# A change to a kernel

A Trainium2 kernel in raw Bass. Each change is traced through the code before it is run; then its result is given, and at the end why.

## The inputs

From the reference program:

~~~python
kernel_name = 'mk_gps_d1_gnn_r16_05cc9f'
~~~

The reference program's inputs, by name, type and shape:

~~~text
x: float32 [625, 1024]
src: int32 [20625]
dst: int32 [20625]
L0_gnn_W: float32 [1024, 1024]
L0_gnn_a: float32 [1, 2048]
L0_mix_w_qkv: float32 [3072, 1024]
L0_mix_w_out: float32 [1024, 1024]
L0_mix_b_out: float32 [1024]
L0_ffn_router_w: float32 [8, 1024]
L0_ffn_rg: float32 [8, 1024, 4096]
L0_ffn_ru: float32 [8, 1024, 4096]
L0_ffn_rd: float32 [8, 4096, 1024]
L0_ffn_sg: float32 [1024, 8192]
L0_ffn_su: float32 [1024, 8192]
L0_ffn_sd: float32 [8192, 1024]
~~~

## The kernel

This version passes the check below. Parts that the changes do not touch are left out, as marked.

~~~python
from contextlib import ExitStack
import numpy as np
import concourse.bass as bass
from concourse import mybir
F32 = mybir.dt.float32
F32R = mybir.dt.float32r
BF16 = mybir.dt.bfloat16
F16 = mybir.dt.float16
I32 = mybir.dt.int32
U32 = mybir.dt.uint32
ALU = mybir.AluOpType
ACT = mybir.ActivationFunctionType
AXX = mybir.AxisListType.X
DMA_SCRATCH = 4096
LOW_SBUF = DMA_SCRATCH + 128
RESID_AT = 16512
P = 128
N = 625
TP = 125
NT = N // TP
D = 1024
KT = D // P
HALF = 512
E = 8
CAP = int(1.25 * N / E)
GROWS = 112
IR = 4 * D
IS = 8 * D
# ... lines 29 to 47 left out
Q = 4
# ... lines 49 to 53 left out
NPROD = 7
STEPS = E * Q
USED0 = RING + 1
ONE = 1
# ... lines 58 to 78 left out
F_A11, F_S3, F_S2, F_A12, F_S1, F_A22, F_S4 = range(NPROD)
# ... lines 80 to 93 left out
class Order:
    def __init__(self, s, gate, sd, rd, a_bank, seq=tuple(range(NPROD)), banks=BANKS, paired=False, sd_units=2):
# ... lines 96 to 99 left out
        self.x_bank = (A0 + 1, A0 + 1) if sd_units == 4 else (A0, A0 + 1)
# ... lines 101 to 104 left out
        last = {R_A11: F_S1, R_A22: F_A22, R_A12: F_S4, R_A21: F_S4}
# ... lines 106 to 122 left out
    def raw(self, u):
        if self.shared(u):
            i = self.seq[u - self.s]
            return SPARE if self.paired and self.sd_units == 2 and i == F_S2 else self.b0 + FACTOR_RAW[i]
        return self.block(u)
def count(e, q, per_step, n):
    return e * (Q * per_step) + (q * per_step + n)
STEP = Order(s=0, gate=(7, 19), sd=15, rd=27, a_bank=(A0, X0), banks=((X0, X0 + 1, X0 + 2, X0 + 3), (R0, R0 + 1, A0, A0 + 1)),
             paired=True, sd_units=4)
FIRST = Order(s=0, sd=7, gate=(9, 17), rd=25, a_bank=(A0, X0), seq=(F_A11, F_A12, F_S3, F_S2, F_S1, F_A22, F_S4),
              banks=((X0, X0 + 1, X0 + 2, X0 + 3), (R0, R0 + 1, X0 + 3, X0 + 2)), paired=True)
LAST = Order(s=24, gate=(0, 8), sd=31, rd=16, a_bank=(A0, X0))
def build(nc, x, src, dst, W, a, w_qkv, w_out, b_out, router_w, rg, ru, rd, sg, su, sd, out):
    ctx = ExitStack()
    sems = {}
    def sem(name):
        if name not in sems:
            sems[name] = ctx.enter_context(nc.semaphore(name))
        return sems[name]
    cursor = [LOW_SBUF]
    def place(name, shape, dt, at=None):
        size = int(np.prod(shape[1:])) * mybir.dt.size(dt)
        size = (size + 31) // 32 * 32
        off = cursor[0] if at is None else at
        if at is None:
            cursor[0] += size
        return nc.alloc_sbuf_tensor_at(name, shape, dt, offset=off)
# ... lines 150 to 157 left out
    resid = place("resid", [TP, NT, D], F32)
    ident = place("ident", [P, P], F32)
# ... lines 160 to 163 left out
    tok_cur = place("tok_cur", [GROWS, 1], U32)
# ... lines 165 to 182 left out
    early_at = here()
    for i in (0, 1):
        c_hi[i] = place(f"c_hi{i}", [P, 1024], F32R)
        c_lo[i] = place(f"c_lo{i}", [P, 1024], F32R)
    early_end = here()
    y_at = here()
    eout_at = here()
    eout = place("eout", [CAP, D], F32)
    sh_at = here()
    sh_hi = place("sh_hi", [P, 2, NP2], F32R)
    sh_lo_at = here()
    sh_lo = place("sh_lo", [P, 2, NP2], F32R)
    s_gate = place("s_gate", [P, 2, NP2], F32, at=sh_at)
    s_up = place("s_up", [P, 2, NP2], F32, at=sh_lo_at)
    xgT_at = here()
    xgT_hi = place("xgT_hi", [P, KT * CAP], F32R)
# ... lines 199 to 205 stand in the diff
    cursor[0] = raw_at
    C = place("C", [TP, NT, SC, 2], F32)
    a_at = here()
    a_bc = place("a_bc", [TP, 2 * D], F32)
    albc = place("albc", [TP, N], F32)
    assert here() <= shared_at, (here(), shared_at)
    cursor[0] = a_at
    fm = [place(f"fm{i}", [P, HALF], F32) for i in range(2)]
    fe = [place(f"fe{i}", [P, HALF], F32) for i in range(2)]
    assert here() <= a_at + 2 * D * 4
    wl = [place(f"wl{i}", [P, 4 * D], F32, at=shared_at + i * 16384) for i in range(2)]
    cursor[0] = shared_at + 2 * 16384
    al = place("al", [TP, NT, 2], F32)
    rinv = place("rinv", [TP, NT], F32)
    diag_at = here()
    diag = place("diag", [TP, NT, TP], F32)
# ... lines 222 to 224 left out
    b_bc = place("b_bc", [TP, D], F32)
# ... lines 226 to 242 left out
    h = place("h", [TP, NT, D], F32, at=h_at)
    xn = place("xn", [TP, NT, D], F32, at=h_at)
    att = [place(f"att{i}", [TP, D], F32, at=h_at + i * 4 * D) for i in range(2)]
    k_at = here()
    kk = place("kk", [TP, NT, D], F32)
    qT = place("qT", [P, PAIRS, NP2], F32, at=k_at)
    y = place("y", [TP, NT, D], F32, at=y_at)
    assert h_at <= early_at and early_end <= y_at, (h_at, early_at, early_end, y_at)
    scr = place("scr", [TP, D], F32, at=k_at)
# ... lines 252 to 258 left out
    assert r_h_at <= late_at
# ... lines 260 to 295 left out
    hh_at = [LOW_SBUF + i * 4 * D for i in range(3)] + [b_at, shared_at + 16384 + 4 * CROW]
    h_hi = [place(f"h_hi{i}", [TP, D], F32R, at=at) for i, at in enumerate(hh_at)]
    h_lo = place("h_lo", [TP, NT, D], F32R, at=h_at)
    assert LOW_SBUF + 3 * 4 * D <= RESID_AT and 4 * CROW + 4 * D <= 16384 and 8 * SC <= CROW
    S = [place(f"S{i}", [TP, NT, E // 2, CAP], BF16, at=at) for i, at in enumerate((eout_at, eout_at))]
    assert NT * E // 2 * CAP * 2 <= 4096
    cursor[0] = LOW_SBUF
# ... lines 303 to 311 left out
    last_raw = [raw_at + (((Q - 1) * BLK + b) % RAW) * 4096 for b in range(LAST.b0 - 2, LAST.b0 + 4)]
    freed, factor = last_raw[:2], last_raw[2:]
    got_at = [eout_at, r_h_at, hT_at, xgT_at] + freed + [factor[r] for r in (R_A11, R_A22, R_A21, R_A12)]
    got = [[place(f"got{c}_{t}", [P, D], F32, at=got_at[2 * t + c]) for t in range(NT)] for c in range(2)]
    def rw_half(i):
        return rwT[:, 0:KT * 2 * E].rearrange("p (k two n) -> p k two n", k=KT, two=2)[:, :, i, :]
    PS = [ctx.enter_context(nc.psum_tensor(f"ps{b}", [P, HALF], F32)) for b in range(8)]
    y_rows = nc.dram_tensor("y_rows", [N, D], F32).ap()
    eout_d = nc.dram_tensor("eout_d", [(E + 1) * CAP, D], F32).ap()
    x_t = x.rearrange("(t p) d -> t p d", p=TP)
    out_t = out.rearrange("(t p) d -> t p d", p=TP)
    y_rows_t = y_rows.rearrange("(t p) d -> t p d", p=TP)
# ... lines 324 to 357 left out
        t, half = divmod(j, 2)
# ... lines 359 to 378 left out
    def raw_full(e, q, b):
        return e * (16 * Q * BLK // RAW) + 16 * ((q * BLK + b) // RAW + 1)
# ... lines 381 to 399 left out
    def _(sp):
# ... lines 401 to 405 left out
        for t in range(NT):
            for rows in (slice(0, GROWS), slice(GROWS, TP)):
                sp.dma_start(resid[rows, t, :], x_t[t, rows]).then_inc(sem("x_in"), 16)
# ... lines 409 to 415 left out
        def step(e, q, order=STEP, part=slice(None), before=STEP):
            gate, up = sg_v[e * Q + q], su_v[e * Q + q]
# ... lines 418 to 420 left out
            over = [sd_v[e * Q + q][:, k:k + 1, :] for k in range(2)]
            blocks = {STEP: shared + inner[0:8] + over + inner[8:16] + down, FIRST: shared + over + inner + down,
                      LAST: inner + down + shared + over}[order]
            for b, v in list(enumerate(blocks))[part]:
                if order is FIRST and b == SPARE:
                    sp.wait_ge(sem("lo_done"), count(e, q, U, U + order.at(F_S2) + 1))
# ... lines 427 to 434 left out
        for t in range(NT):
            sp.wait_ge(sem("y_done"), t + 1)
            for rows in (slice(0, GROWS), slice(GROWS, TP)):
                sp.dma_start(y_rows_t[t, rows], y[rows, t, :]).then_inc(sem("y_stored"), 16)
        step(0, 0, FIRST, slice(6, BLK))
        for q in range(1, Q):
            step(0, q, before=FIRST if q == 1 else STEP)
        with sp.Fori(1, E - 1) as e:
            for q in range(Q):
                step(e, q)
        for q in range(Q):
            step(E - 1, q, LAST if q == Q - 1 else STEP)
        SPLIT = (slice(0, GROWS), slice(GROWS, TP))
        for t in range(NT - 1):
            sp.wait_ge(sem("sd_added"), count(E - 1, Q - 1, 2 * NT, 2 * t + 2 + ONE))
            for rows in SPLIT:
                sp.dma_start(out_t[t, rows], resid[rows, t, :]).then_inc(sem("out_stored"), 16)
        for half in range(2):
            c = slice(half * HALF, (half + 1) * HALF)
            sp.wait_ge(sem("sd_added"), count(E - 1, Q - 1, 2 * NT, 2 * (NT - 1) + half + 1 + ONE))
            for rows in SPLIT:
                sp.dma_start(out_t[NT - 1, rows, c], resid[rows, NT - 1, c]).then_inc(sem("out_stored"), 16)
        sp.wait_ge(sem("out_stored"), 2 * 16 * (NT + 1))
    @block.gpsimd
    def _(pool):
# ... lines 460 to 474 left out
        link(nc.gpsimd.affine_select(out=ident[:], in_=ones[:], pattern=[[-1, P]], compare_op=ALU.is_equal,
# ... lines 476 to 482 left out
                            allow_small_or_imprecise_dtypes=True))
        link(nc.gpsimd.iota(iotacap[:], [[1, CAP]], base=0, channel_multiplier=0,
                            allow_small_or_imprecise_dtypes=True))
        link(nc.gpsimd.iota(tok_b[:, :, 0], [[0, NT]], base=0, channel_multiplier=1,
                            allow_small_or_imprecise_dtypes=True))
        link(nc.gpsimd.iota(tok_b[:, :, 1], [[1, NT]], base=0, channel_multiplier=0,
                            allow_small_or_imprecise_dtypes=True))
        nc.gpsimd.memset(rwT[:].bitcast(F32), 0.0).then_inc(sem("const_done"), 1)
        pool.wait_ge(sem("rwT_lo"), 1)
        pool.dma_start(b_bc[:], b_out.partition_broadcast(TP)).then_inc(sem("b_in"), 16)
        pool.wait_ge(sem("b_in"), 16)
        pool.wait_ge(sem("xn_done"), NT)
        for t in range(NT):
            nc.gpsimd.tensor_tensor(resid[:, t, :], resid[:, t, :], b_bc[:], ALU.add).then_inc(sem("biased"), 1)
        pool.wait_ge(sem("agg_ps"), 2 * NT)
# ... lines 498 to 509 stand in the diff
        def turn_over(e):
            pool.wait_ge(sem("rd_added"), e * (2 * Q) + 2)
            pool.dma_start(eout_d[bass.ds(e * CAP, CAP), :], eout[:]).then_inc(sem("eout_stored"), 16)
            pool.wait_ge(sem("eout_stored"), e * 16 + 16)
            pool.sem_inc(sem("turns"), 1)
# ... lines 515 to 526 stand in the diff
        pool.wait_ge(sem("eout_stored"), 16 * (E + 1))
        for t in range(NT):
            for c in range(2):
                if t >= 2:
                    last = (LAST.s - 2, LAST.s - 1, LAST.s + F_S1, LAST.s + F_A22, LAST.s + F_S4,
                            LAST.s + F_S4)[2 * (t - 2) + c]
                    pool.wait_ge(sem("lo_done"), count(E - 1, Q - 1, U, U + last + 1))
                nc.gpsimd.indirect_dma_start(
                    out=got[c][t][:], out_offset=None, in_=eout_d,
                    in_offset=bass.IndirectOffsetOnAxis(ap=pos_u[:, c, t:t + 1], axis=0)).then_inc(
                        sem(f"g_in{c}_{t}"), 16)
    @block.scalar
    def _(act):
        def count_group(gr, between):
            for i, c in enumerate(ACT_CHUNKS):
                col = gr * EG + c
# ... lines 543 to 588 left out
        def factor_hi(e, q, order, i):
# ... lines 590 to 596 left out
            if order is FIRST and i in (F_A22, F_S4):
# ... lines 598 to 615 left out
        for half in range(2):
# ... lines 617 to 653 left out
        for half in range(2):
# ... lines 655 to 680 left out
        factor_hi(0, 0, FIRST, F_A12)
# ... lines 682 to 713 left out
        def step(e, q, order=STEP):
            def hi(u):
                if order.shared(u):
                    return factor_hi(e, q, order, order.seq[u - order.s])
                r = order.raw(u)
                act.wait_ge(raw_sem(q, r), raw_full(e, q, r))
                act.wait_ge(sem("unit_used"), count(e, q, U, u + 1 - RING + USED0))
                if order is STEP and u in (order.sd + 2, order.sd + 3):
                    act.wait_ge(sem("down_sums"), count(e, q, 4, 2 * (u - order.sd - 1)))
                nc.scalar.copy(c_hi[u % RING][:], raw_at_(q, r)[:]).then_inc(
                    sem("hi_done"), 1 + (U - order.units) * (u == order.units - 1))
            def silu_routed(b):
                act.wait_ge(sem("unit_used"), count(e, q, U, order.a_end[b] + USED0))
                act.wait_ge(sem("tlo_done"), count(e, q, 2, ONE))
                nc.scalar.activation(r_h[b][:], PS[order.a_bank[b]][0:CAP, :], ACT.Silu).then_inc(sem("silu_done"), 1)
# ... lines 729 to 733 left out
            def seed(j, n):
                a, c, b, d = order.banks[j]
                to = {TO_B: b, TO_C: c, TO_D: d}[n]
                product_done(j, {TO_B: F_A11, TO_C: F_S2, TO_D: F_S1}[n])
                nc.scalar.copy(PS[to][:, 0:HW], PS[a][:, 0:HW]).then_inc(sem("seeded"), 1)
            def keep_e7(j):
                product_done(j, F_S3)
                nc.scalar.copy(s_up[:, j, 0:HW], PS[order.banks[j][3]][:, 0:HW]).then_inc(sem("seeded"), 1)
            def silu_shared(j, hf):
                product_done(j, (F_A12, F_S4)[hf])
                if order is FIRST and j == 0 and hf == 0:
                    act.wait_ge(sem("y_stored"), 2 * 16 * NT)
                nc.scalar.activation(s_gate[:, j, hf * HW:(hf + 1) * HW], PS[order.banks[j][2 + hf]][:, 0:HW],
                                     ACT.Silu).then_inc(sem("silu_done"), 1)
# ... lines 748 to 754 left out
            def turned_hi(b):
                act.wait_ge(sem("t_done"), count(e, q, 2, b + 1))
                nc.scalar.copy(hT_hi[:, b * 4 * CAP:(b + 1) * 4 * CAP],
                               PS[T_BANK[b]][:, 0:4 * CAP]).then_inc(sem("thi_done"), 1)
            def inner_hi(j):
                act.wait_ge(sem("sh_mult"), count(e, q, 2, j + 1 + ONE))
# ... lines 761 to 764 left out
            def down_seed(n):
                p = n % 2
                act.wait_ge(sem("down_ps"), count(e, q, 16, (D_P1A, D_P1B, D_P6A, D_P6B, D_P5A, D_P5B)[n]))
                if n == 1:
                    act.wait_ge(sem("silu_done"), count(e, q, 6, order.silu_r + 1))
# ... lines 770 to 775 left out
            def last_seed(half):
                act.wait_ge(sem("sd_added"), count(e, q, 2 * NT, ONE))
                act.wait_ge(sem("s_up"), count(e, q, 4, 4 + ONE))
                act.wait_ge(sem("t4_out"), count(e, q, 2, 0))
                act.wait_ge(sem("silu_done"), count(e, q, 6, 1))
                nc.scalar.copy(PS[DOWN_LAST[half]][0:TP, :],
                               resid[:, NT - 1, half * HALF:(half + 1) * HALF]).then_inc(sem("t4_seeded"), 1)
            def last_out(half):
                act.wait_ge(sem("down_ps"), count(e, q, 16, (D_TA, D_TB)[half]))
                nc.scalar.copy(resid[:, NT - 1, half * HALF:(half + 1) * HALF],
                               PS[DOWN_LAST[half]][0:TP, :]).then_inc(sem("t4_out"), 1)
            def routed_out(half):
                act.wait_ge(sem("unit_used"), count(e, q, U, USED0))
                act.wait_ge(sem("eout_clear"), e + (1 if q == 0 else 2))
                nc.scalar.copy(eout[:, half * HALF:(half + 1) * HALF],
                               PS[R0 + half][0:CAP, :]).then_inc(sem("rd_added"), 1)
            def routed_seed(half):
                act.wait_ge(sem("rd_added"), count(e, q, 2, half + 1))
# ... lines 794 to 801 stand in the diff
                for u in range(6):
                    hi(u)
                routed_out(0)
                routed_out(1)
                for u in range(6, 15):
                    hi(u)
                silu_routed(0)
                for u in range(15, 19):
                    hi(u)
                turned_hi(0)
                for u in range(19, 23):
                    hi(u)
                silu_routed(1)
                for u in range(23, 25):
                    hi(u)
                turned_hi(1)
# ... lines 818 to 822 left out
            if order is FIRST:
# ... lines 824 to 839 left out
                hi(4)
                block_hi(T4)
                logits_out(0)
                logits_out(1)
                keep_e7(0)
                hi(5)
                hi(6)
                keep_e7(1)
                softmax_exp()
                seed(0, TO_C)
                seed(1, TO_C)
                hi(7)
                seed(0, TO_D)
                hi(8)
                seed(1, TO_D)
                silu_shared(0, 1)
# ... lines 856 to 863 stand in the diff
                for u in range(23, 27):
                    hi(u)
                turned_hi(0)
                for u in range(27, 31):
                    hi(u)
                silu_routed(1)
                hi(31)
                turned_hi(1)
# ... lines 872 to 893 stand in the diff
            seed(1, TO_C)
            hi(9)
            silu_shared(0, 0)
            silu_shared(1, 0)
            hi(10)
            seed(0, TO_D)
            seed(1, TO_D)
            hi(11)
            hi(12)
            silu_shared(0, 1)
            silu_shared(1, 1)
            hi(13)
            inner_hi(0)
            inner_hi(1)
            hi(14)
            inner_sums_hi()
# ... lines 910 to 918 left out
            down_seed(0)
            down_seed(1)
            last_out(0)
            last_out(1)
            hi(21)
            for n in range(2, 6):
                down_seed(n)
            for u in range(22, 27):
                hi(u)
            if q == 0:
                act.sem_inc(sem("eout_seeded"), 2)
            else:
                routed_seed(0)
                routed_seed(1)
            hi(27)
            hi(28)
            silu_routed(1)
            turned_hi(0)
# ... lines 937 to 942 stand in the diff
        act.sem_inc(sem("h_hi"), 3)
        act.sem_inc(sem("down_seeded"), 6)
        for q in range(Q):
            step(0, q, FIRST if q == 0 else STEP)
        with act.Fori(1, E - 1) as e:
            for q in range(Q):
                step(e, q)
        for q in range(Q):
            step(E - 1, q, LAST if q == Q - 1 else STEP)
    @block.vector
    def _(dve):
        chain = [0]
        def link(ins):
            chain[0] += 1
            ins.then_inc(sem("dve_chain"), 1)
# ... lines 958 to 1043 left out
        def factor_sum(e, q, order, i):
            b11, b21, b22, b12 = [order.b0 + r for r in (R_A11, R_A21, R_A22, R_A12)]
            ra, rc, rd_, rb = [raw_at_(q, b)[:] for b in (b11, b21, b22, b12)]
            if i == F_S3:
# ... lines 1048 to 1050 left out
            elif i == F_S2:
                dve.wait_ge(raw_sem(q, b22), raw_full(e, q, b22))
                dve.wait_ge(sem("lo_done"), count(e, q, U, U + order.s + F_S3 + 1))
                ins = V.tensor_tensor(rc, rd_, rc, ALU.subtract)
            elif i == F_S1:
                dve.wait_ge(sem("sums"), count(e, q, 4, SUM_BEFORE[F_S2]))
                ins = V.tensor_tensor(ra, rc, ra, ALU.add)
            else:
                dve.wait_ge(sem("lo_done"), count(e, q, U, U + order.s + F_A12 + 1))
# ... lines 1060 to 1088 left out
        for t in range(NT):
            for c in range(2):
# ... lines 1091 to 1094 left out
                link(V.tensor_tensor_reduce(out=scr[:], in0=h[:, t, :], in1=a_bc[:, c * D:(c + 1) * D], scale=1.0,
                                            scalar=0.0, op0=ALU.mult, op1=ALU.add, accum_out=al[:, t, c:c + 1]))
            V.tensor_scalar(diag[:, t, :], ident[0:TP, 0:TP], al[:, t, 0:1], None,
# ... lines 1098 to 1106 left out
        def feature_min(n, ps, parts, cols, scale=None):
            if n >= 2:
                dve.wait_ge(sem("fe_done"), n - 1)
            if scale is None:
# ... lines 1111 to 1118 left out
        def k_map(half, t, g, between=None):
# ... lines 1120 to 1125 left out
            if g is not None and t < 4:
# ... lines 1127 to 1252 left out
        factor_lo(0, 0, FIRST, F_A12)
# ... lines 1254 to 1273 left out
        dve.sem_inc(sem("rd_added"), 2)
        for name in ("h_done", "sh_mult", "sh_ready", "s_up", "tlo_done", "sd_added"):
            dve.sem_inc(sem(name), ONE)
# ... lines 1277 to 1368 left out
        def routed_add(used, cleared):
            dve.wait_ge(sem("unit_used"), used)
            dve.wait_ge(sem("eout_clear"), cleared)
            dve.wait_ge(sem("rd_added"), 2 * Q * E)
            for half in range(2):
                r = eout[:, half * HALF:(half + 1) * HALF]
                V.tensor_tensor(r, PS[R0 + half][0:CAP, :], r, ALU.add).then_inc(sem("rd_added"), 1)
        def choice_add(t, c):
            dve.wait_ge(sem(f"g_in{c}_{t}"), 16)
            link(V.scalar_tensor_tensor(out=resid[:, t, :], in0=got[c][t][0:TP, :], scalar=wts[:, c, t:t + 1],
                                        in1=resid[:, t, :], op0=ALU.mult, op1=ALU.add))
        def step(e, q, order=STEP):
            def lo(u):
                if order.shared(u):
                    return factor_lo(e, q, order, order.seq[u - order.s])
                r = order.raw(u)
                dve.wait_ge(sem("hi_done"), count(e, q, U, u + 1))
                V.tensor_tensor(c_lo[u % RING][:], raw_at_(q, r)[:], c_hi[u % RING][:].bitcast(F32),
                                ALU.subtract).then_inc(sem("lo_done"), 1 + (U - order.units) * (u == order.units - 1))
            def sums(i):
                factor_sum(e, q, order, i)
            def factors(between=None, tokens=False):
# ... lines 1391 to 1396 stand in the diff
                lo(order.s + F_S2)
                lo(order.s + F_A12)
                sums(F_S4)
                if between:
# ... lines 1401 to 1408 stand in the diff
                dve.wait_ge(sem("unit_used"), count(e, q, U, order.gate[b] + 8 + USED0))
                V.tensor_tensor(r_h[b][:], PS[order.a_bank[b] + 1][0:CAP, :], r_h[b][:], ALU.mult).then_inc(sem("h_done"), 1)
            def shared_up(j):
                a, c, b, d = order.banks[j]
                if j == 0:
                    dve.wait_ge(sem("s_half"), count(e, q, NPROD, order.at(F_A22) - order.s + 1))
                else:
                    dve.wait_ge(sem("unit_used"), count(e, q, U, order.at(F_A22) + 1 + USED0))
                dve.wait_ge(sem("seeded"), count(e, q, 8, order.seeded(j, TO_D)))
                if order is FIRST and j == 0:
                    dve.wait_ge(sem("y_stored"), 2 * 16 * NT)
                V.tensor_tensor(s_up[:, j, HW:NP2], PS[a][:, 0:HW], s_up[:, j, 0:HW], ALU.add).then_inc(sem("s_up"), 1)
                dve.wait_ge(sem("s_up"), count(e, q, 4, 2 * j + 1 + ONE))
                V.tensor_tensor(s_up[:, j, 0:HW], PS[c][:, 0:HW], s_up[:, j, 0:HW], ALU.add).then_inc(sem("s_up"), 1)
            def shared_mult(j):
                dve.wait_ge(sem("silu_done"), count(e, q, 6, order.silus(j, 1)))
                dve.wait_ge(sem("s_up"), count(e, q, 4, 2 * j + 2 + ONE))
                V.tensor_tensor(s_up[:, j, :], s_up[:, j, :], s_gate[:, j, :], ALU.mult).then_inc(sem("sh_mult"), 1)
            def shared_inner(j):
                shared_mult(j)
                dve.wait_ge(sem("sh_mult"), count(e, q, 2, j + 1 + ONE))
                V.tensor_copy(sh_hi[:, j, :], s_up[:, j, :]).then_inc(sem("sh_hi_done"), 1)
                dve.wait_ge(sem("sh_hi_done"), 2 * (order is LAST) + j + 1)
                V.tensor_tensor(sh_lo[:, j, :], s_up[:, j, :], sh_hi[:, j, :].bitcast(F32),
                                ALU.subtract).then_inc(sem("sh_ready"), 1 + j)
            def inner_sums():
                dve.wait_ge(sem("sh_mult"), count(e, q, 2, 2 + ONE))
# ... lines 1436 to 1458 left out
                V.tensor_tensor(b12, b22, b12, ALU.subtract).then_inc(sem("down_sums"), 1)
                dve.wait_ge(sem("lo_done"), count(e, q, U, U + order.sd + 2))
                dve.wait_ge(sem("down_sums"), count(e, q, 4, 2))
                V.tensor_tensor(b22, b22, b11, ALU.subtract).then_inc(sem("down_sums"), 1)
                dve.wait_ge(sem("down_sums"), count(e, q, 4, 3))
                V.tensor_tensor(b21, b21, b22, ALU.subtract).then_inc(sem("down_sums"), 1)
            def down_add(bank, at, t, half, n=1):
                r = resid[:, t, half * HALF:(half + 1) * HALF]
                dve.wait_ge(sem("down_ps"), count(e, q, 16, at))
                V.tensor_tensor(r, PS[bank][0:TP, :], r, ALU.add).then_inc(sem("sd_added"), n)
            def p7_add(p):
                dve.wait_ge(sem("down_ps"), count(e, q, 16, (D_P7A, D_P7B)[p]))
                V.tensor_tensor(p7[:, p, :], PS[DOWN_D[p]][0:TP, :], p7[:, p, :], ALU.add).then_inc(sem("p7_added"), 1)
            def turned_lo(b):
                s = slice(b * 4 * CAP, (b + 1) * 4 * CAP)
# ... lines 1474 to 1482 stand in the diff
                t, half = divmod(n, 2)
                r = resid[:, t, half * HALF:(half + 1) * HALF]
                dve.wait_ge(sem("sd_done"), 2 * NT * (order is LAST) + n + 1)
                V.tensor_tensor(r, PS[X0 + n % 4][0:TP, :], r, ALU.add).then_inc(sem("sd_added"), 1)
            cleared = e + (1 if q == 0 else 2)
            if order is LAST:
                for u in range(15):
                    lo(u)
                dve.wait_ge(sem("t4_out"), count(e, q, 2, 0))
                for p in range(2):
                    for half in range(2):
                        r = resid[:, 2 * p + 1, half * HALF:(half + 1) * HALF]
                        link(V.tensor_tensor(r, p7[:, p, :], r, ALU.add))
                routed_inner(0)
                for u in range(15, 19):
# ... lines 1498 to 1521 left out
            if order is FIRST:
# ... lines 1523 to 1531 left out
                lo(4)
                block_lo(T4)
                choose()
                lo(5)
                lo(6)
                choose_two()
                lo(7)
                lo(8)
                shared_up(0)
                slots()
                shared_inner(0)
                shared_up(1)
                slot_tokens(1, slice(0, 1))
                shared_inner(1)
                for n in range(0, 8):
                    if n % 2 == 0:
# ... lines 1548 to 1555 stand in the diff
                    lo(u)
                    if u == 14:
                        more_slots(0)
                    if u == 16:
                        slot_tokens(2, slice(1, E // 2))
                        more_slots(1)
                    if u == 20:
                        slot_tokens(3, slice(E // 2, E))
                routed_inner(0)
                for u in range(23, 27):
                    lo(u)
                turned_lo(0)
                for u in range(27, 31):
                    lo(u)
                routed_inner(1)
                lo(31)
                turned_lo(1)
                lo(32)
                return
# ... lines 1575 to 1582 stand in the diff
                    choice_row(1)
            shared_up(0)
            lo(12)
            shared_up(1)
            shared_mult(0)
            shared_mult(1)
            inner_sums()
            lo(13)
            inner_lo(0)
            inner_lo(1)
            lo(14)
            lo(15)
            lo(16)
            down_sums()
            inner_sums_lo()
            lo(17)
# ... lines 1599 to 1603 left out
            p7_add(1)
            lo(21)
            for p in range(2):
                down_add(DOWN_B[p], (D_P2A, D_P2B)[p], 2 * p, 0, 1 if p else 3)
            for p in range(2):
                dve.wait_ge(sem("down_seeded"), count(e, q, 6, 5 + p))
                down_add(DOWN_A[p], (D_P5A, D_P5B)[p], 2 * p + 1, 1)
            lo(22)
            for p in range(2):
                down_add(DOWN_C[p], (D_P4A, D_P4B)[p], 2 * p + 1, 0)
            for p in range(2):
                down_add(DOWN_D[p], (D_P3A, D_P3B)[p], 2 * p, 1)
            for u in range(23, 29):
                lo(u)
            turned_lo(0)
            lo(29)
            routed_inner(1)
            lo(30)
            lo(31)
# ... lines 1623 to 1628 stand in the diff
            step(0, q, FIRST if q == 0 else STEP)
        for e in range(1, E - 1):
            for q in range(Q):
                step(e, q)
        for q in range(Q):
            step(E - 1, q, LAST if q == Q - 1 else STEP)
    @block.tensor
    def _(pe):
        MM = nc.tensor.matmul
        TR = nc.tensor.transpose
        def turn_tokens(n, src_, j):
            if n >= len(fill_banks(n)):
                pe.wait_ge(sem("turned_lo"), n + 1 - len(fill_banks(n)))
            for k in range(4):
                c = (4 * (j % 2) + k) * P
                m = TR(fill_bank(n)[:, k * TP:(k + 1) * TP], src_[:, c:c + P], ident[0:TP, 0:TP])
# ... lines 1645 to 1807 left out
        for j in range(2 * NT):
# ... lines 1809 to 1816 left out
            for k in range(4):
                c = (4 * (j % 2) + k) * P
                m = TR(fill_bank(YT0 + j)[:, k * TP:(k + 1) * TP], y[:, j // 2, c:c + P], ident[0:TP, 0:TP])
# ... lines 1820 to 1836 left out
        def turn_logits():
            pe.wait_ge(sem("lgT_out"), 2)
            for t in range(NT):
                m = TR(PS[LG_BANK][0:TP, t * 2 * E:(t + 1) * 2 * E], lgT[:, t * TP:(t + 1) * TP], ident[0:2 * E, 0:2 * E])
# ... lines 1841 to 1855 left out
        def step(e, q, order=STEP):
# ... lines 1857 to 1877 left out
            def product(j, i):
                a, c, b, d = order.banks[j]
                bank = (a, d, a, b, a, c, d)
                after = {F_S2: TO_B, F_A12: TO_B, F_S1: TO_C, F_A22: TO_C, F_S4: TO_D}
                u = order.at(i)
                t = FACTOR_TOK[i]
                split(u)
                if order is FIRST and j == 0:
                    pe.wait_ge(sem("block_lo"), BLK_LO.index(t) + 1)
                if i == F_S3 and order is FIRST:
                    pe.wait_ge(sem("silu_done"), count(e, q, 6, order.silus(1, 0)))
                elif i == F_S3 and j == 1 and order is LAST:
                    pe.wait_ge(sem("silu_done"), count(e, q, 6, order.silus(0, 1)))
                if i in after:
                    pe.wait_ge(sem("seeded"), count(e, q, 8, order.seeded(j, after[i])))
                for k in range(4):
                    col = slice(k * 256 + j * P, k * 256 + (j + 1) * P)
                    m = three(PS[bank[i]][:, 0:HW], c_hi[u % RING][:, col], c_lo[u % RING][:, col],
                              tok_hi[t][:, k, :], tok_lo[t][:, k, :], k == 0 and i not in after, k == 3,
                              skip=(i in after))
                m.then_inc(sem("unit_used" if j else "s_half"), 1)
            def products(j):
                for i in order.seq:
                    product(j, i)
            def turn_inner(b):
                for k in range(4):
# ... lines 1904 to 1916 stand in the diff
                if n >= 4:
                    pe.wait_ge(sem("sd_added"), count(e, q, 2 * NT, n - 3 + ONE))
                c = slice(half * HALF, (half + 1) * HALF)
                for j in tiles:
                    u = order.sd + j
                    split(u)
                    ts = slice(t * TP, (t + 1) * TP)
                    m = three(PS[X0 + n % 4][0:TP, :], sh_hi[:, j, ts], sh_lo[:, j, ts],
                              c_hi[u % RING][:, c], c_lo[u % RING][:, c], j == 0, j == 1)
                    if n == 2 * NT - 1 and j == 0:
                        m.then_inc(sem("unit_used"), 1)
                if 1 in tiles:
                    m.then_inc(sem("sd_done"), 1)
            def routed_down(k0, k1):
                seeded = order is STEP and q > 0
                for k in range(k0, k1):
                    u = order.rd + k
                    if k == 0 and seeded:
                        pe.wait_ge(sem("eout_seeded"), count(e, q, 2, 2))
                    if k % 4 == 0:
                        pe.wait_ge(sem("tlo_done"), count(e, q, 2, k // 4 + 1 + ONE))
                    split(u)
                    xs = slice(k * CAP, (k + 1) * CAP)
                    for half in range(2):
                        c = slice(half * HALF, (half + 1) * HALF)
                        m = three(PS[R0 + half][0:CAP, :], hT_hi[:, xs], hT_lo[:, xs],
                                  c_hi[u % RING][:, c], c_lo[u % RING][:, c], k == 0 and not seeded, k == 7, skip=seeded)
                    m.then_inc(sem("unit_used"), 1 + (U - order.units) * (u == order.units - 1))
            def down_product(bank, l_hi, l_lo, u, half, first, last=True, added=None):
                c = slice(half * HALF, (half + 1) * HALF)
                return three(PS[bank][0:TP, :], l_hi, l_lo, c_hi[u % RING][:, c], c_lo[u % RING][:, c], first, last,
                             skip=not first if added is None else added)
# ... lines 1949 to 1951 left out
            def shared_down_products():
                s0, s1, s2, s3 = range(order.sd, order.sd + 4)
                done = sem("down_ps")
                def mixed(i, p):
                    return hs_hi[:, i, p, :], hs_lo[:, i, p, :]
                pe.wait_ge(sem("silu_done"), count(e, q, 6, 4))
                pe.wait_ge(sem("sh_ready"), count(e, q, 3, 2 + ONE))
# ... lines 1959 to 1970 left out
                pe.wait_ge(sem("sh_ready"), count(e, q, 3, 3 + ONE))
                for p in range(2):
                    if p == 1:
                        pe.wait_ge(sem("h_done"), count(e, q, 2, 1 + ONE))
# ... lines 1975 to 1990 left out
            if order is LAST:
                pe.wait_ge(sem("tlo_done"), count(e, q, 2, ONE))
                routed_up(0)
                pe.wait_ge(sem("sd_added"), count(e, q, 2 * NT, ONE))
                routed_up(1, (0,))
                pe.wait_ge(sem("h_done"), count(e, q, 2, 1 + ONE))
                turn_inner(0)
                routed_up(1, (1,))
                pe.wait_ge(sem("rd_added"), count(e, q, 2, 2))
                routed_down(0, 2)
                pe.wait_ge(sem("h_done"), count(e, q, 2, 2 + ONE))
                turn_inner(1)
                routed_down(2, 8)
                products(0)
                pe.wait_ge(sem("rd_added"), count(e, q, 2, 4))
                products(1)
                pe.wait_ge(sem("sh_ready"), count(e, q, 3, 1 + ONE))
                for n in range(4):
                    if n >= 2:
                        pe.wait_ge(sem("silu_done"), count(e, q, 6, order.silu_s + n + 1))
                    shared_down(n, (0,))
                pe.wait_ge(sem("sh_ready"), count(e, q, 3, 3 + ONE))
# ... lines 2013 to 2015 left out
            pe.wait_ge(sem("sd_added"), count(e, q, 2 * NT, ONE))
            if order is FIRST:
                pe.wait_ge(sem("rd_added"), count(e, q, 2, 2))
                for i in (F_A11, F_A12):
                    product(0, i)
                    product(1, i)
                logits()
                product(0, F_S3)
                turn_logits()
                product(1, F_S3)
                for i in (F_S2, F_S1):
                    product(0, i)
                    product(1, i)
                product(0, F_A22)
                ranks()
                product(0, F_S4)
                product(1, F_A22)
                product(1, F_S4)
                pe.wait_ge(sem("S_first"), 1)
                slot_tokens(True, range(1))
                pe.wait_ge(sem("sh_ready"), count(e, q, 3, 1 + ONE))
                for n in range(4):
                    if n == 2:
                        pe.wait_ge(sem("silu_done"), count(e, q, 6, order.silus(1, 1)))
                    shared_down(n, (0,))
                pe.wait_ge(sem("sh_ready"), count(e, q, 3, 3 + ONE))
# ... lines 2042 to 2048 stand in the diff
                pe.wait_ge(sem("S_done"), 1)
                slot_tokens(False, range(1, E // 2))
                routed_up(0, (1,))
                pe.wait_ge(sem("S_done"), 2)
                slot_tokens(False, range(E // 2, E))
                pe.wait_ge(sem("sd_added"), count(e, q, 2 * NT, 2 * NT + ONE))
                routed_up(1, (0,))
                pe.wait_ge(sem("h_done"), count(e, q, 2, 1 + ONE))
                turn_inner(0)
                routed_up(1, (1,))
                pe.wait_ge(sem("tok_done"), 3)
                routed_down(0, 2)
                pe.wait_ge(sem("h_done"), count(e, q, 2, 2 + ONE))
                turn_inner(1)
# ... lines 2063 to 2089 stand in the diff
            pe.wait_ge(sem("silu_done"), count(e, q, 6, order.silus(1, 1)))
            routed_up(0, (1,))
            shared_down_products()
            pe.wait_ge(sem("sd_added"), count(e, q, 2 * NT, 5 + ONE))
            routed_up(1, (0,))
            pe.wait_ge(sem("h_done"), count(e, q, 2, 1 + ONE))
            pe.wait_ge(sem("sd_added"), count(e, q, 2 * NT, 2 * NT + ONE))
            turn_inner(0)
            routed_up(1, (1,))
# ... lines 2099 to 2105 stand in the diff
        for e in range(1, E - 1):
            for q in range(Q):
                step(e, q)
        for q in range(Q):
            step(E - 1, q, LAST if q == Q - 1 else STEP)
    ctx.close()
_INS = ["x", "src", "dst", "L0_gnn_W", "L0_gnn_a", "L0_mix_w_qkv", "L0_mix_w_out", "L0_mix_b_out",
        "L0_ffn_router_w", "L0_ffn_rg", "L0_ffn_ru", "L0_ffn_rd", "L0_ffn_sg", "L0_ffn_su", "L0_ffn_sd"]
def laid_out(name, v):
    if name in ("L0_mix_w_qkv", "L0_mix_w_out"):
        return v.T
    if name == "L0_ffn_router_w":
        return v.T.reshape(KT, P, E).transpose(1, 0, 2).reshape(P, KT * E)
    return v
def kernel(**inputs):
    import numpy as _np
# ... lines 2122 to 2130 left out
    res = nc.dram_tensor("out_0", (N, D), _mybir.dt.float32, kind="ExternalOutput").ap()
# ... lines 2132 to 2134 left out
~~~

## The check

Each version is built for the chip and then run in the instruction-level simulator with its race detector on. The run must end, and the outputs must be finite and agree with the reference within bounds. A version can fail by a data race, a semaphore race, a deadlock, NaN or inf, wrong values, a read of memory that it has not written, or a refusal by the build. The simulator fills memory that was never written with NaN and refuses most reads of bytes that still belong to an earlier tile.

## Change 1, to the kernel above

~~~diff
--- before.py
+++ after.py
@@ -199,7 +199,8 @@
     xgT_lo = place("xgT_lo", [P, KT * CAP], F32R)
     r_h_at = here()
     r_h = [place(f"r_h{i}", [CAP, HALF], F32) for i in range(2)]
-    xg = place("xg", [GROWS, D], F32, at=r_h_at)
+    xg_first = place("xg_first", [GROWS, D], F32, at=r_h_at)
+    xg = place("xg", [GROWS, D], F32, at=LOW_SBUF)
     assert here() <= 229344, here()
     shared_at = raw_at + 24576
     conv_at = shared_at + 2 * 4 * KT * NP2
@@ -498,12 +499,12 @@
         link(nc.gpsimd.memset(p7[:], 0.0))
         nc.gpsimd.memset(vv[:, :, :, P:VW], 1.0).then_inc(sem("v_ones"), 1)
         pool.wait_ge(sem("tok_done"), 1)
-        def gather():
+        def gather(rows):
             nc.gpsimd.indirect_dma_start(
-                out=xg[:], out_offset=None, in_=y_rows,
+                out=rows[:], out_offset=None, in_=y_rows,
                 in_offset=bass.IndirectOffsetOnAxis(ap=tok_cur[:, 0:1], axis=0)).then_inc(sem("xg_in"), 16)
         link(nc.gpsimd.tensor_copy(tok_cur[0:CAP, :], tok_u[:, 0:1]))
-        gather()
+        gather(xg_first)
         pool.wait_ge(sem("tok_done"), 3)
         link(nc.gpsimd.memset(eout[:], 0.0))
         pool.sem_inc(sem("eout_clear"), 1)
@@ -515,12 +516,13 @@
             nc.gpsimd.memset(eout[:], 0.0).then_inc(sem("eout_clear"), 1)
         with pool.Fori(0, E - 1) as e:
             turn_over(e)
-            pool.wait_ge(sem("t_done"), e * (2 * Q) + 2 * Q)
+            pool.wait_ge(sem("xgT_ps"), e * 2 + 2)
             pool.sem_inc(sem("turns"), 1)
             nc.gpsimd.tensor_copy(tok_cur[0:CAP, :], tok_u[:, bass.ds(e + 1, 1)]).then_inc(sem("tok_copied"), 1)
             pool.wait_ge(sem("tok_copied"), e + 1)
+            pool.wait_ge(sem("down_ps"), e * (16 * Q) + 16 * Q)
             pool.sem_inc(sem("turns"), 1)
-            gather()
+            gather(xg)
         turn_over(E - 1)
         pool.wait_ge(sem("rd_added"), 2 * Q * E + 2)
         pool.dma_start(eout_d[E * CAP:(E + 1) * CAP, :], eout[:]).then_inc(sem("eout_stored"), 16)
@@ -794,8 +796,8 @@
                 act.wait_ge(sem("sd_added"), count(e, q, 2 * NT, (6, 8)[half] + ONE))
                 nc.scalar.copy(PS[R0 + half][0:CAP, :],
                                eout[:, half * HALF:(half + 1) * HALF]).then_inc(sem("eout_seeded"), 1)
-            def tokens_hi(half):
-                act.wait_ge(sem("xgT_ps"), e * 2 + (half + 1))
+            def tokens_hi(x, half):
+                act.wait_ge(sem("xgT_ps"), x * 2 + (half + 1))
                 nc.scalar.copy(xgT_hi[:, half * 4 * CAP:(half + 1) * 4 * CAP],
                                PS[order.x_bank[half]][:, 0:4 * CAP]).then_inc(sem("xg_hi"), 1)
             if order is LAST:
@@ -856,8 +858,8 @@
                 silu_shared(1, 1)
                 for u in range(9, 14):
                     hi(u)
-                tokens_hi(0)
-                tokens_hi(1)
+                tokens_hi(0, 0)
+                tokens_hi(0, 1)
                 for u in range(14, 23):
                     hi(u)
                 silu_routed(0)
@@ -872,22 +874,20 @@
                 hi(32)
                 return
             hi(0)
+            if q == 0:
+                tokens_hi(e, 1)
             hi(1)
+            routed_out(0)
             hi(2)
             hi(3)
-            routed_out(0)
             routed_out(1)
             seed(0, TO_B)
             hi(4)
             seed(1, TO_B)
-            if q == 0:
-                tokens_hi(0)
             hi(5)
             hi(6)
+            hi(7)
             keep_e7(0)
-            hi(7)
-            if q == 0:
-                tokens_hi(1)
             keep_e7(1)
             hi(8)
             seed(0, TO_C)
@@ -937,6 +937,8 @@
             for u in range(29, 35):
                 hi(u)
             turned_hi(1)
+            if q == Q - 1:
+                tokens_hi(e + 1, 0)
         act.sem_inc(sem("eout_seeded"), 2)
         act.sem_inc(sem("t4_seeded"), 2)
         act.sem_inc(sem("t4_out"), 2)
@@ -1391,6 +1393,8 @@
                 sums(F_S3)
                 lo(order.s + F_A11)
                 lo(order.s + F_S3)
+                if tokens:
+                    tokens_lo(e, 1)
                 sums(F_S2)
                 dve.wait_ge(sem("lo_done"), count(e, q, U, U + order.s + F_A11 + 1))
                 sums(F_S1)
@@ -1401,8 +1405,6 @@
                     between()
                 lo(order.s + F_S1)
                 lo(order.s + F_A22)
-                if tokens:
-                    tokens_lo(0)
                 lo(order.s + F_S4)
             def routed_inner(b):
                 dve.wait_ge(sem("silu_done"), count(e, q, 6, order.silu_r + b + 1))
@@ -1474,9 +1476,9 @@
                 dve.wait_ge(sem("thi_done"), count(e, q, 2, b + 1))
                 V.tensor_tensor(hT_lo[:, s], PS[T_BANK[b]][:, 0:4 * CAP], hT_hi[:, s].bitcast(F32),
                                 ALU.subtract).then_inc(sem("tlo_done"), 1)
-            def tokens_lo(half):
+            def tokens_lo(x, half):
                 s = slice(half * 4 * CAP, (half + 1) * 4 * CAP)
-                dve.wait_ge(sem("xg_hi"), e * 2 + (half + 1))
+                dve.wait_ge(sem("xg_hi"), x * 2 + (half + 1))
                 V.tensor_tensor(xgT_lo[:, s], PS[order.x_bank[half]][:, 0:4 * CAP], xgT_hi[:, s].bitcast(F32),
                                 ALU.subtract).then_inc(sem("xgT_ready"), 1)
             def shared_add(n):
@@ -1548,8 +1550,8 @@
                         lo(9 + n // 2)
                     shared_add(n)
                 lo(13)
-                tokens_lo(0)
-                tokens_lo(1)
+                tokens_lo(0, 0)
+                tokens_lo(0, 1)
                 shared_add(8)
                 shared_add(9)
                 for u in range(14, 23):
@@ -1575,8 +1577,6 @@
             factors(tokens=q == 0)
             for u in range(7, 12):
                 lo(u)
-                if q == 0 and u == 7:
-                    tokens_lo(1)
                 if e == 0 and q == 1 and u == 8:
                     kept()
                     choice_row(0)
@@ -1623,6 +1623,8 @@
             turned_lo(1)
             for u in range(32, 35):
                 lo(u)
+                if q == Q - 1 and u == 33:
+                    tokens_lo(e + 1, 0)
         for name, n in (("down_sums", 4), ("h_sums", 4), ("p7_added", 2)):
             dve.sem_inc(sem(name), n)
         for q in range(Q):
@@ -1904,13 +1906,15 @@
                     m = TR(PS[T_BANK[b]][:, k * CAP:(k + 1) * CAP], r_h[b][:, k * P:(k + 1) * P],
                            ident[0:CAP, 0:CAP])
                 m.then_inc(sem("t_done"), 1)
-            def turn_expert(halves=(0, 1)):
-                pe.wait_ge(sem("xg_in"), e * 16 + 16)
-                pe.wait_ge(sem("tlo_done"), count(e, q, 2, ONE))
+            def turn_expert(x, halves=(0, 1)):
+                pe.wait_ge(sem("xg_in"), x * 16 + 16)
                 for half in halves:
+                    if half == 1 and order is STEP:
+                        pe.wait_ge(sem("xgT_ready"), x * 2 + 1)
                     for k in range(4):
                         c = (4 * half + k) * P
-                        m = TR(PS[order.x_bank[half]][:, k * CAP:(k + 1) * CAP], xg[0:CAP, c:c + P], ident[0:CAP, 0:CAP])
+                        m = TR(PS[order.x_bank[half]][:, k * CAP:(k + 1) * CAP],
+                               (xg if order is STEP else xg_first)[0:CAP, c:c + P], ident[0:CAP, 0:CAP])
                     m.then_inc(sem("xgT_ps"), 1)
             def shared_down(n, tiles=(0, 1)):
                 t, half = divmod(n, 2)
@@ -2042,7 +2046,8 @@
                 for n in range(2 * NT):
                     if n == 8:
                         pe.wait_ge(sem("tok_done"), 1)
-                        turn_expert()
+                        pe.wait_ge(sem("tlo_done"), count(e, q, 2, ONE))
+                        turn_expert(0)
                     shared_down(n, (1,) if n < 4 else (0, 1))
                 pe.wait_ge(sem("xgT_ready"), 2)
                 routed_up(0, (0,))
@@ -2063,27 +2068,14 @@
                 routed_down(2, 8)
                 return
             product(0, F_A11)
-            product(0, F_S3)
             pe.wait_ge(sem("rd_added"), count(e, q, 2, 1))
             product(1, F_A11)
-            if q == 0:
-                turn_expert((0,))
-                product(0, F_S2)
-                pe.wait_ge(sem("xgT_ready"), e * 2 + 1)
-                turn_expert((1,))
-                product(0, F_A12)
-                pe.wait_ge(sem("xgT_ready"), e * 2 + 2)
-                for i in (F_S3, F_S2, F_A12):
-                    product(1, i)
-            else:
-                product(1, F_S3)
-                for i in (F_S2, F_A12):
-                    product(0, i)
-                    product(1, i)
-            for i in (F_S1, F_A22, F_S4):
+            product(0, F_S3)
+            pe.wait_ge(sem("xgT_ready"), e * 2 + 2)
+            product(1, F_S3)
+            for i in (F_S2, F_A12, F_S1, F_A22, F_S4):
                 product(0, i)
                 product(1, i)
-            pe.wait_ge(sem("xgT_ready"), e * 2 + 2)
             pe.wait_ge(sem("tlo_done"), count(e, q, 2, ONE))
             pe.wait_ge(sem("silu_done"), count(e, q, 6, order.silus(1, 0)))
             routed_up(0, (0,))
@@ -2099,7 +2091,13 @@
             routed_down(0, 2)
             pe.wait_ge(sem("h_done"), count(e, q, 2, 2 + ONE))
             turn_inner(1)
-            routed_down(2, 8)
+            routed_down(2, 5)
+            if q == Q - 1:
+                turn_expert(e + 1, (0,))
+            routed_down(5, 7)
+            if q == Q - 1:
+                turn_expert(e + 1, (1,))
+            routed_down(7, 8)
         pe.sem_inc(sem("down_ps"), 16)
         for q in range(Q):
             step(0, q, FIRST if q == 0 else STEP)
~~~

### Trace

1. Hunks in order.
 - Layout: `xg_first` takes the old place at `r_h_at`; `xg` moves to `LOW_SBUF` = 4224, 4096 bytes on 112 partitions.
 - Pool: `gather(rows)`; the `t_done` wait is replaced by `xgT_ps`, and a `down_ps` wait is added before the gather.
 - ACT: `tokens_hi(x, half)`; half 1 moves after `hi(0)`, half 0 to the end of step q = 3; `routed_out` and `keep_e7` are shifted.
 - DVE: `tokens_lo(x, half)`; half 1 goes into `factors`, half 0 after `lo(33)`.
 - PE: `turn_expert(x, halves)` moves into `routed_down` of q = 3; product order at the start of STEP changes, and so do the `xgT_ready` waits.

2. Pool counts. At e = 0, `turn_over(0)` needs `rd_added` 2, the initial DVE increment. Next comes `xgT_ps` >= 2, from FIRST's `turn_expert(0)`. `down_ps` >= 64 is 16 from `pe.sem_inc(sem("down_ps"), 16)` plus 16 for each of steps (0,1), (0,2), (0,3). At e = 3 the values are 26, 8 and 256. At e = 6 they are 50, 14 and 448, and the gather fetches expert 7 during step (6,3). LAST occurs only in (7,3), so no eighth turn is asked for.

3. Is `tok_cur` overwritten while the earlier gather still reads it? `xgT_ps` >= 2e+2 follows PE transposes that waited for `xg_in` >= 16e+16. The Trainium skill on DMA says the full 16 means all data has landed, so that gather is over. The copy into `tok_cur` is then ordered before the gather by `tok_copied`. `tok_u` for later experts is covered by the earlier wait on `tok_done` 3.

4. What else lives at `LOW_SBUF`? `h_hi[0..2]` fill 4224 to 16512 early, long before (0,3). Later tenants come from two places that are left out: the code after the first `cursor = [LOW_SBUF]`, lines 150 to 157, and the code after `cursor[0] = LOW_SBUF`, lines 303 to 311. The guard fits a tenant read by the down products, such as `hs_hi`/`hs_lo`: its last readers are the PE matmuls counted by `down_ps`, and the gather waits for all 16 of that step. If a persistent tenant such as `p7` stood first, the gather would destroy it. No printed line places it there, so this remains an unseen point and not a finding.

5. Does the next use of that area overtake the read of `xg`? `turn_expert(e+1, (1,))` is issued before unit 34 of (e,3). The next `inner_sums` waits on `sh_mult`, which depends on PE products of the following step. The skill's TensorE text says matmuls start and complete in program order, so the transposes have read `xg` before then.

6. First expert. The Pool gathers into `xg_first`; PE in FIRST picks `xg_first` through `order is STEP`. The `tlo_done` wait that left `turn_expert` is written just before the FIRST call. Banks there are (A0, A0+1) and `xgT_ready` goes to 2. The `r_h` overlay is the same as before.

7. Bank A0+1 at the end of (e,3). STEP has `x_bank` = (A0+1, A0+1). Routed gate/up for b = 0 used A0 and A0+1; PE already waited `h_done` 1+ONE, so the DVE multiply has read A0+1. Batch 1 uses X0 and X0+1. Could `T_BANK` include A0+1, with the old `tlo_done` wait gone? `routed_down(2, 5)` includes k = 4, where `k % 4 == 0` waits `tlo_done` for k//4+1+ONE = 3, both turned halves read. The transpose comes after that. Down-product banks were read by DVE before `lo(23)` and by ACT's `last_out` before `hi(21)`, while units 27 and up come later on both queues.

8. The two halves share the bank. Half 0 raises `xgT_ps` to 2x+1; ACT copies it and raises `xg_hi`; DVE subtracts and raises `xgT_ready` to 2x+1. Half 1 waits exactly that: for x = 1, value 3. Half 1 then gives `xgT_ps` 4, `xg_hi` 4 and `xgT_ready` 4. `product(1, F_S3)` writes banks[1][3] = A0+1 and stands behind `xgT_ready` >= e*2+2 = 4 at e = 1. No access to the bank is left unordered.

9. Are `xgT_hi`/`xgT_lo` overwritten too early? The last readers for expert e are the `routed_up` calls of (e,3), before `turn_expert` on PE. `tokens_hi(e+1, 0)` waits for a later PE increment, and `tokens_lo` waits for `xg_hi`. Readers of expert e+1 come after the `xgT_ready` wait in step (e+1,0); q = 1 to 3 already satisfy it.

10. Deadlock walk at (e,3). PE stops at k = 4 (unit 31) until `turned_lo(1)`, which needs `turned_hi(1)` after `hi(34)`; that dependence was there before. PE then does unit 31 and half 0, needing only `xg_in`, whose gather needs only `down_ps`, passed long before. ACT passes `tokens_hi(e+1, 0)`. DVE does `lo(32)`, `lo(33)`, then `tokens_lo`, waiting on ACT alone. PE units 32 and 33 have their data and half 1 gets `xgT_ready`. Unit 34 needs `lo(34)`, which comes after `tokens_lo`. No cycle.

11. Deadlock walk at (e,0). ACT `hi(0)` needs a unit 35-RING of the previous step. The passing wait at k = 4 lets `hi(34)` run with only unit 30 used, so RING is at least 4 and unit 31 suffices. `tokens_hi(e, 1)` needs half 1, issued before unit 34. DVE does `lo` of units 0 and 1, then `tokens_lo(e, 1)`. ACT reaches `hi(1)` without needing DVE's half 1. `routed_out(0)` needs unit 34 and `eout_clear` e+1, from `turn_over(e-1)`, which preceded the gather. PE's `rd_added` wait is then met. `sums(F_S2)` after `tokens_lo` is merely delayed.

12. Reordered products. PE runs (0,A11), (1,A11), (0,S3), (1,S3). `unit_used` still rises unit 0 then 1, and `s_half` keeps its j = 0 order. Bank R0 is behind `rd_added`; R0+1 is not written until `seed(1, TO_C)`, which waits for `product(1, F_S2)`, and that product waited for `seeded` from `seed(1, TO_B)`, issued on ACT after `routed_out(1)`. Seed counting stays 0B, 1B, e7(0), e7(1), as `keep_e7` moved without changing that order.

13. Accumulation. Transposes between pieces of `routed_down` touch A0+1, while R0 and R0+1 accumulate; they are different banks, so the skill's PSUM zero region leaves their bits alone. The later S3 product starts with k == 0 and `i not in after`, so it clears the transposes' bits. The operands are fp32 with the identity, as before.

14. Weighing. No printed line yields a race, cycle or stale read. The riskiest access is the gather into `xg` at `LOW_SBUF`, closed against down-product operands by `pool.wait_ge(sem("down_ps"), e * (16 * Q) + 16 * Q)`; the tenant list itself is unseen. The forecast is a pass.

Verdict before the run: it passes the check (chance of passing: 77 in 100).

### Result

The version passed the check. It also gave the right result on a Trainium2 chip.

## Why change 1 passed

A near version failed with a data race:

~~~text
RaceCondition: Single-core race (core 0)
WRITE(r_h0_116) without proper synchronization with prior op WRITE(xg_118) that updates xg_in to 32, but this WRITE only waited on xg_in >= 16. The prior op is SDMA packets on SWDGE queue 0 (qPoolDynamic) engines 0,1,2,3,4,5,6,7,8,9,10,11,12,13,14,15 (#5 on engine 0).
Prior Instruction I-1686 :  PL DMACopy out=[dt.float32@xg_118_set:[[1024, 112], [1, 1024]]] in=[dt.float32@y_rows_set:[[1024, 625], [1, 1024]], dt.uint32@tok_cur_59_set:[[1, 112], [1, 1]], R[Pool_last_index_1684]] queue=qPoolDynamic mode=Copy oob_is_err=True cce_op=AluOpType.bypass single_packet=False ant_dge_precooked=False  update:S[xg_in]+=16
[cut]
~~~

From that version to this one (the hunks that bear on the fault; 4 others are left out):

~~~diff
--- before.py
+++ after.py
@@ -200,5 +200,6 @@
     r_h_at = here()
     r_h = [place(f"r_h{i}", [CAP, HALF], F32) for i in range(2)]
-    xg = place("xg", [GROWS, D], F32, at=r_h_at)
+    xg_first = place("xg_first", [GROWS, D], F32, at=r_h_at)
+    xg = place("xg", [GROWS, D], F32, at=LOW_SBUF)
     assert here() <= 229344, here()
     shared_at = raw_at + 24576
@@ -499,10 +500,10 @@
         nc.gpsimd.memset(vv[:, :, :, P:VW], 1.0).then_inc(sem("v_ones"), 1)
         pool.wait_ge(sem("tok_done"), 1)
-        def gather():
+        def gather(rows):
             nc.gpsimd.indirect_dma_start(
-                out=xg[:], out_offset=None, in_=y_rows,
+                out=rows[:], out_offset=None, in_=y_rows,
                 in_offset=bass.IndirectOffsetOnAxis(ap=tok_cur[:, 0:1], axis=0)).then_inc(sem("xg_in"), 16)
         link(nc.gpsimd.tensor_copy(tok_cur[0:CAP, :], tok_u[:, 0:1]))
-        gather()
+        gather(xg_first)
         pool.wait_ge(sem("tok_done"), 3)
         link(nc.gpsimd.memset(eout[:], 0.0))
@@ -517,10 +518,10 @@
             turn_over(e)
             pool.wait_ge(sem("xgT_ps"), e * 2 + 2)
-            pool.wait_ge(sem("rd_added"), e * (2 * Q) + 3)
             pool.sem_inc(sem("turns"), 1)
             nc.gpsimd.tensor_copy(tok_cur[0:CAP, :], tok_u[:, bass.ds(e + 1, 1)]).then_inc(sem("tok_copied"), 1)
             pool.wait_ge(sem("tok_copied"), e + 1)
+            pool.wait_ge(sem("down_ps"), e * (16 * Q) + 16 * Q)
             pool.sem_inc(sem("turns"), 1)
-            gather()
+            gather(xg)
         turn_over(E - 1)
         pool.wait_ge(sem("rd_added"), 2 * Q * E + 2)
@@ -1914,5 +1914,6 @@
                     for k in range(4):
                         c = (4 * half + k) * P
-                        m = TR(PS[order.x_bank[half]][:, k * CAP:(k + 1) * CAP], xg[0:CAP, c:c + P], ident[0:CAP, 0:CAP])
+                        m = TR(PS[order.x_bank[half]][:, k * CAP:(k + 1) * CAP],
+                               (xg if order is STEP else xg_first)[0:CAP, c:c + P], ident[0:CAP, 0:CAP])
                     m.then_inc(sem("xgT_ps"), 1)
             def shared_down(n, tiles=(0, 1)):
~~~

The change fetches the next expert's rows earlier in the current expert's last step, (e,3), so it could most easily have broken on the bytes the gather overwrites. `xg = place("xg", [GROWS, D], F32, at=LOW_SBUF)` takes later gathers off `r_h`. `pool.wait_ge(sem("down_ps"), e * (16 * Q) + 16 * Q)` holds each until the down products of step (e,3) are complete, 64 at e = 0. The later tenants of `LOW_SBUF` (lines 150 to 157 and 303 to 311) are left out, so that this wait covers them all is likely, not shown.

In the near version `xg` still stood at `r_h_at`, and the gather at e = 0 waited, besides `turn_over(0)` and `tok_copied` 1, only for `xgT_ps` 2 and `rd_added` 3. Steps (0,1) to (0,3) still write `r_h`. The message names the pair: a write of `r_h0_116` against the gather into `xg_118` that takes `xg_in` to 32, while the writer had seen only 16. Which step made that write is not named.

The kernel before the change shared the bytes safely. Its gather waited for `t_done` `e * (2 * Q) + 2 * Q`, the expert's last `r_h` transposes, and `turn_expert` waited for `xg_in` before the next `routed_up`.

The deciding rule comes from the message and the code: a writer of shared bytes must be ordered against the gather, by the gather's full `xg_in` count behind it when it comes later, or by the gather's own wait for it when it comes earlier. The Trainium skill's DMA text agrees that only the full count means all data landed.

The trace in hindsight. Step 4, with the `down_ps` line weighed in step 14, decided it. Step 10 is false in "whose gather needs only down_ps": it also stands behind `turn_over(e)` (`rd_added` e*8+2 and `eout_stored` e*16+16), `xgT_ps` 2e+2 and `tok_copied` e+1. All of these can be met without the waiting transposes, so no cycle follows. The other counts recompute. The trace never asked why later gathers had to leave `r_h`, the race the near version shows; step 6 treats only the first expert's overlay. Step 4 rests on left-out lines; the pass settles its doubt about a persistent tenant for these runs only.

To carry over. When a DMA into a buffer overlaid on working storage is moved earlier, list every other reader and writer of those bytes and find the wait that orders each against the DMA: behind the DMA's full count when it comes later, or by the DMA's own wait for it when it comes earlier; if there is none and the buffer is moved, check that the new place has such waits for its own readers and writers.
